# A change to a kernel

A Trainium2 kernel in raw Bass. Each change is traced through the code before it is run; then its result is given, and at the end why.

## The inputs

From the reference program:

~~~python
kernel_name = 'mk_seq_preln_d1_jaxref_r8_c625b3'
~~~

The reference program's inputs, by name, type and shape:

~~~text
L0_attn_x: float32 [4, 1024, 256]
L0_attn_Wqa: float32 [256, 64]
L0_attn_Wqb: float32 [64, 3072]
L0_attn_Wkva: float32 [256, 128]
L0_attn_Wkvb: float32 [64, 4096]
L0_attn_Wout: float32 [2048, 256]
L0_ffn_gate_w: float32 [64, 256]
L0_ffn_mask_up_w: float32 [8, 256, 8]
L0_ffn_gate_proj_w: float32 [8, 176, 256]
L0_ffn_up_proj_w: float32 [8, 176, 256]
L0_ffn_down_proj_w: float32 [8, 256, 176]
L0_ffn_inv_map: int32 [8, 8]
~~~

## The kernel

This version passes the check below. Parts that the changes do not touch are left out, as marked.

~~~python
import numpy as np
import concourse.bass as bass
from concourse import mybir
from contextlib import ExitStack
F32 = mybir.dt.float32
F32R = mybir.dt.float32r
BF16 = mybir.dt.bfloat16
I32 = mybir.dt.int32
ALU = mybir.AluOpType
ACT = mybir.ActivationFunctionType
AX = mybir.AxisListType
B, N, D = 4, 1024, 256
H, NOPE, VD, ROPE = 16, 128, 128, 64
QH = NOPE + ROPE
RANK = 64
P = 128
KC = D // P
NT = N // P
PAIRS = H // 2
SCALE = 1.0 / np.sqrt(QH)
EPS = 1e-5
NEG = -3.0e38
G, GS, I, E, TOPK = 8, 8, 176, 64, 8
GI = G * I
MC = GI // P
GU = 2 * I
QC = 512
# ... lines 28 to 36 left out
def mm(nc, out, lhsT, rhs, start, stop):
    return nc.tensor.matmul(out, lhsT, rhs, start=start, stop=stop, skip_group_check=True)
# ... lines 39 to 44 left out
def vector_waits(nc, spots, semaphore, value):
    nc.vector.wait_ge(semaphore, value)
    nc.vector.memset(spots.next(), 0.0)
def attention_weights(nc, t, ins):
    with ExitStack() as ctx:
        def sb(name, shape, dt=F32):
            return ctx.enter_context(nc.sbuf_tensor(name, shape, dt))
        def sem(name):
            return ctx.enter_context(nc.semaphore(name))
# ... lines 54 to 61 left out
        ps = ctx.enter_context(nc.psum_tensor("wps", [P, 8, 512], F32))
# ... lines 63 to 133 left out
        def _(dve):
# ... lines 135 to 153 left out
            for h in range(H):
                r = 64 * (h % 2)
                dve.wait_ge(prod_h, h + 1)
                cols = wq[:, h // 2, 0, h % 2, 64:128]
# ... lines 158 to 162 left out
def attention(nc, t, ins):
    with ExitStack() as ctx:
        def sb(name, shape, dt=F32):
            return ctx.enter_context(nc.sbuf_tensor(name, shape, dt))
        def sem(name):
            return ctx.enter_context(nc.semaphore(name))
# ... lines 169 to 181 left out
        stats, aggr = sb("stats", [P, NT, 6]), sb("aggr", [P, NT, 2])
        vareps, std, rstd = sb("vareps", [P, NT]), sb("std", [P, NT]), sb("rstd", [P, NT])
        spot_v = Spots(sb("spot_v", [1, 64]))
        xn = psb[:, 0, 0:NT * D].rearrange("p (t d) -> p t d", t=NT)
        banks = ctx.enter_context(nc.psum_tensor("aps", [P, 8, 512], F32))
# ... lines 187 to 189 left out
        x_loaded, x_stored = sem("x_loaded"), sem("x_stored")
        zeroed = sem("v_zeroed")
        st1, st2, st3, st4, st5 = (sem("stats_done"), sem("aggr_done"), sem("vareps_done"), sem("std_done"),
                                   sem("rstd_done"))
        xn_ready = sem("xn_ready")
        xT_ps, xT_h, xT_l = sem("xT_ps"), sem("xT_h"), sem("xT_l")
# ... lines 196 to 211 left out
        x2_v = t.x2_dram.rearrange("b (t p) d -> b p t d", p=P)
# ... lines 213 to 233 left out
        def plan(g):
# ... lines 235 to 239 left out
            rest = xs[2:]
# ... lines 241 to 253 left out
        def _(sp):
            with sp.Fori(0, B) as b:
                sp.wait_ge(x_stored, b * 16 + 1)
                sp.dma_start(xb[:], x_v[bass.ds(b, 1)].rearrange("a p t d -> (a p) t d")).then_inc(x_loaded, 16)
                sp.dma_start(wqs[:].bitcast(F32), t.wq_dram[0]).then_inc(wq_loaded, 16)
                with sp.Fori(0, PAIRS) as r:
                    sp.wait_ge(q_ps, b * Q_BATCH + r * 4 + 4)
                    sp.dma_start(wqs[:].bitcast(F32), t.wq_dram[bass.ds(r + 1, 1)].rearrange("a p l h c -> (a p) l h c"))\
                        .then_inc(wq_loaded, 16)
                sp.wait_ge(q_ps, b * Q_BATCH + Q_BATCH)
                sp.wait_ge(x2_ready, b * NT + NT)
                sp.dma_start(x2_v[bass.ds(b, 1)].rearrange("a p t d -> (a p) t d"), xb[:]).then_inc(x_stored, 16)
            sp.wait_ge(x_stored, 16 * B + 1)
        @block.tensor
        def _(pe):
            with pe.Fori(0, B) as b:
                for n in range(4):
                    k, g = n // 2, n % 2
                    pe.wait_ge(xn_ready, b * NT + 4 * (g + 1))
# ... lines 273 to 275 left out
                    last.then_inc(xT_ps, 1)
                pe.wait_ge(xT_l, b * 4 + 4)
# ... lines 278 to 283 left out
                for c in range(NC2):
                    project(banks[:, 4 + c, :], t.wqa, slice(0, P), c).then_inc(xq_ps, 1)
                for c in range(NC2):
                    kb = (6, 0)[c]
                    project(banks[:, kb, :], t.wk, slice(0, P), c)
                    project(banks[0:64, kb + 1, :], t.wk, slice(P, 192), c).then_inc(k_ps, 1)
                for g in range(2):
                    for i in range(4):
                        tok = slice((4 * g + i) * P, (4 * g + i + 1) * P)
# ... lines 293 to 298 left out
                def q_job(slot, q, base):
                    a, c = UNITS[q % 4]
                    if q % 4 == 0:
                        pe.wait_ge(wq_loaded, base)
# ... lines 303 to 308 left out
                def s_job(slot, v, j, qbase):
# ... lines 310 to 313 left out
                    tok = slice((4 * c + j) * P, (4 * c + j + 1) * P)
# ... lines 315 to 323 left out
                    mm(nc, sps[:, slot, i, m - P:m], t.ident_b[:], t.mask_b[:], False, True).then_inc(s_ready, 1)
# ... lines 325 to 344 left out
                with pe.Fori(0, PAIRS) as r:
# ... lines 346 to 360 left out
                    def pv_job(n):
# ... lines 362 to 367 left out
                        cols = slice(64, 192) if a == 0 else slice(0, P)
# ... lines 369 to 396 left out
                for pr in range(PAIRS):
                    pe.wait_ge(ol_rdy, b * PAIRS + pr + 1)
                    for i in range(NT):
                        tok = slice(i * P, (i + 1) * P)
# ... lines 401 to 408 left out
        def _(act):
            with act.Fori(0, B) as b:
                act.wait_ge(st3, b + 1)
                nc.scalar.activation(std[:], vareps[:], ACT.Sqrt).then_inc(st4, 1)
                for n in range(4):
                    k, g = n // 2, n % 2
                    act.wait_ge(xT_ps, b * 4 + n + 1)
                    nc.scalar.copy(qh[:, k, g * QC:(g + 1) * QC], banks[:, n, :]).then_inc(xT_h, 1)
                for c in range(NC2):
                    act.wait_ge(xq_ps, b * 2 + c + 1)
                    nc.scalar.copy(xq[:, c * QC:(c + 1) * QC], banks[:, 4 + c, :]).then_inc(xq_h, 1)
# ... lines 420 to 425 left out
                for c in range(NC2):
                    cols = slice(c * QC, (c + 1) * QC)
                    act.wait_ge(k_add, b * 2 + c + 1)
                    nc.scalar.copy(kTh[:, cols], rot1[:, c, :]).then_inc(k_high, 1)
                def q_high_job(q, qbase):
                    a, c = UNITS[q % 4]
                    act.wait_ge(q_add, qbase + q + 1)
                    nc.scalar.copy(qh[:, a, c * QC:(c + 1) * QC], rot1[:, q % 2, :]).then_inc(q_high, 1)
# ... lines 434 to 447 left out
                with act.Fori(0, PAIRS) as r:
# ... lines 449 to 452 left out
                    def high_job(n):
# ... lines 454 to 456 left out
                        nc.scalar.copy(pTh[:, n % 3, s:QC], tps[:, n % 3, s:QC]).then_inc(t_high, 1)
                    def l_job(c):
                        act.wait_ge(l_ps, obase + c + 2)
                        slot = BSLOT[("l", c, 0)]
                        nc.scalar.copy(linv_b[:, c, :], sps[:, slot, 0, :]).then_inc(l_sb, 1)
                    late = []
                    for g in range(4):
                        due = []
# ... lines 465 to 484 left out
                for pr in range(PAIRS):
                    if pr >= 2:
                        act.wait_ge(y_used, b * (PAIRS - 1) + pr - 1)
                    nc.scalar.copy(qh[:, pr % 2, :], osb[:, pr, :]).then_inc(oh_rdy, 1)
        @block.vector
        def _(dve):
            nc.vector.memset(spot_v.tensor[:], 0.0).then_inc(x_stored, 1)
# ... lines 492 to 497 left out
            with dve.Fori(0, B) as b:
                dve.wait_ge(x_loaded, b * 16 + 16)
                for i in range(NT):
                    nc.vector.bn_stats(stats[:, i, :], xb[:, i, :]).then_inc(st1, 1)
                vector_waits(nc, spot_v, st1, b * NT + NT)
                for i in range(NT):
                    nc.vector.bn_aggr(aggr[:, i, :], stats[:, i, :]).then_inc(st2, 1)
                dve.wait_ge(st2, b * NT + NT)
                nc.vector.tensor_scalar(vareps[:], aggr[:, :, 1], EPS, None, ALU.add).then_inc(st3, 1)
                dve.wait_ge(st4, b + 1)
                nc.vector.reciprocal(rstd[:], std[:]).then_inc(st5, 1)
                dve.wait_ge(st5, b + 1)
                for i in range(NT):
                    nc.vector.tensor_scalar(xn[:, i, :], xb[:, i, :], aggr[:, i, 0:1], rstd[:, i:i + 1],
                                            ALU.subtract, ALU.mult).then_inc(xn_ready, 1)
                for n in range(4):
                    k, g = n // 2, n % 2
                    dve.wait_ge(xT_h, b * 4 + n + 1)
                    cols = slice(g * QC, (g + 1) * QC)
                    nc.vector.tensor_tensor(ql[:, k, cols], banks[:, n, :], qh[:, k, cols].bitcast(F32),
                                            ALU.subtract).then_inc(xT_l, 1)
                for c in range(NC2):
                    cols = slice(c * QC, (c + 1) * QC)
                    dve.wait_ge(xq_h, b * 2 + c + 1)
                    nc.vector.tensor_tensor(xq[64:128, cols], banks[64:128, 4 + c, :], xq[64:128, cols].bitcast(F32),
                                            ALU.subtract).then_inc(xq_rdy, 1)
                for c in range(NC2):
                    cols = slice(c * QC, (c + 1) * QC)
# ... lines 526 to 528 left out
                    nc.vector.tensor_tensor(rot2[:, c, :], banks[0:64, kb + 1, :], t.sinT[:, cols],
                                            ALU.mult).then_inc(k_rot, 1)
                for g in range(2):
                    dve.wait_ge(v_h, b * 2 + g + 1)
                    nc.vector.tensor_tensor(vl[:, 4 * g:4 * g + 4, 64:128],
                                            banks[:, 2 + g, 0:256].rearrange("p (t c) -> p t c", t=4),
                                            vh[:, 4 * g:4 * g + 4, 64:128].bitcast(F32), ALU.subtract).then_inc(v_rdy, 1)
                def max_job(v, j, sbase):
# ... lines 537 to 539 left out
                    nc.vector.tensor_reduce(out=nmax[:, v % 2, j:j + 1],
                                            in_=sps[:, slot, :, :].rearrange("p b n -> p (b n)")[:, 0:PW[c][j]],
                                            axis=AX.X, op=ALU.max, negate=True).then_inc(m_ready, 1)
                def inv_job(v, sbase, rep=None):
# ... lines 544 to 546 left out
                    nc.vector.reciprocal(linv[:, v % 2, :], lsum[:, v % 2, :]).then_inc(l_inv, 1)
                def rot_job(slot, q, qbase):
                    c = UNITS[q % 4][1]
                    cols = slice(c * QC, (c + 1) * QC)
# ... lines 551 to 554 left out
                    nc.vector.tensor_tensor(rot2[:, q % 2, :], sps[0:64, slot, 1, :], t.sinT[:, cols],
                                            ALU.mult).then_inc(q_rot, 1)
# ... lines 557 to 564 left out
                with dve.Fori(0, PAIRS) as r:
# ... lines 566 to 570 left out
                    def low_job(n):
                        s = t_cols(n)
                        dve.wait_ge(t_high, tbase + n + 1)
                        nc.vector.tensor_tensor(pTl[:, n % 3, s:QC], tps[:, n % 3, s:QC],
                                                pTh[:, n % 3, s:QC].bitcast(F32), ALU.subtract).then_inc(t_low, 1)
                    def o_job(c):
                        dve.wait_ge(pv_done, tbase + sum(TU[:2 * c + 2]) + 3)
                        dve.wait_ge(l_sb, obase + c + 1)
                        nc.vector.tensor_tensor(osb[:, bass.ds(r, 1), c * QC:(c + 1) * QC]
                                                .rearrange("p a n -> p (a n)"),
                                                ops, linv_b[:, c, :], ALU.mult).then_inc(o_sb, 1)
# ... lines 582 to 597 left out
                for pr in range(PAIRS):
                    dve.wait_ge(oh_rdy, b * PAIRS + pr + 1)
                    nc.vector.tensor_tensor(ql[:, pr % 2, :], osb[:, pr, :], qh[:, pr % 2, :].bitcast(F32),
                                            ALU.subtract).then_inc(ol_rdy, 1)
                for i in range(NT):
                    dve.wait_ge(y_ready, b * NT + i + 1)
                    nc.vector.tensor_tensor(xb[:, i, :], banks[:, i, 0:D], xb[:, i, :], ALU.add).then_inc(x2_ready, 1)
        @block.gpsimd
        def _(pool):
            def split(buf, oh, ol, added, high, done, n):
# ... lines 608 to 610 left out
                nc.gpsimd.tensor_tensor(ol, rot1[:, buf, :], oh.bitcast(F32), ALU.subtract).then_inc(done, 1)
            nc.gpsimd.memset(ones[:], 1.0).then_inc(l_rep, 1)
            pool.wait_ge(l_rep, 1)
            with pool.Fori(0, B) as b:
                for c in range(NC2):
                    pool.wait_ge(k_rot, b * 2 + c + 1)
                    cols = slice(c * QC, (c + 1) * QC)
                    split(c, kTh[:, cols], kTl[:, cols], k_add, k_high, k_rdy, b * 2 + c)
                def split_job(q, qbase):
                    a, c = UNITS[q % 4]
                    cols = slice(c * QC, (c + 1) * QC)
# ... lines 622 to 625 left out
                with pool.Fori(0, PAIRS) as r:
                    qbase = pool.snap(b * Q_BATCH + r * 4)
                    ubase = pool.snap(b * (PAIRS * 4 + 1) + r * 4)
                    def rep_job(u):
# ... lines 630 to 633 left out
                        nc.gpsimd.tensor_tensor(lrep[:, :, 64 * a:64 * a + 64],
                                                linv[:, u % 2, :].unsqueeze(2).to_broadcast([P, 4, 64]),
                                                ones[:].unsqueeze(2).to_broadcast([P, 4, 64]), ALU.mult)\
                            .then_inc(l_rep, 1)
                    rbase_o = pool.snap(b * (PAIRS * 2) + r * 2 + 1)
                    rep_job(0)
                    rep_job(1)
                    rep_job(2)
                    for q in range(4, 7):
                        split_job(q, qbase)
                    rep_job(3)
# ... lines 645 to 650 stand in the diff
        def sem(name):
            return ctx.enter_context(nc.semaphore(name))
        raw = sb("f_raw", [P, 3, MC * D])
        wth, wtl = sb("wth", [P, KC, 2 * GI], F32R), sb("wtl", [P, KC, 2 * GI], F32R)
        dh, dl = sb("dh", [P, MC, D], F32R), sb("dl", [P, MC, D], F32R)
        mu_raw, mu4 = sb("mu_raw", [P, KC, G, GS]), sb("mu4", [P, KC, G, 32])
        mwh, mwl = sb("mwh", [P, GU], F32R), sb("mwl", [P, GU])
        mw = sb("mw", [P, G, GU], F32R)
        gw_raw = sb("gw_raw", [E, D])
        gwh, gwl = sb("gwh", [P, KC, E], F32R), sb("gwl", [P, KC, E], F32R)
        hl_mask, eid = sb("hl_mask", [P, 2]), sb("eid", [P, 2])
        words = ins["inv_map"].shape[0] // E
        inv_raw = sb("inv_raw", [P, words * E], I32)
# ... lines 664 to 680 stand in the diff
        act_sb = sb("act_sb", [P, 2, GI])
        aTh, aTl = sb("aTh", [P, 2, MC, P], F32R), sb("aTl", [P, 2, MC, P], F32R)
        banks = ctx.enter_context(nc.psum_tensor("fps", [P, 8, 512], F32))
        loaded, chain = sem("f_loaded"), sem("f_dve_chain")
        w_ps, w_h, w_l = sem("f_w_ps"), sem("f_w_high"), sem("f_w_low")
        mu_rdy, mw_ps, mw_h, mw_rdy = sem("mu_ready"), sem("mw_ps"), sem("mw_high"), sem("mw_ready")
        x_loaded, x_stored = sem("f_x_loaded"), sem("f_x_stored")
        st1, st2, st3, st4 = sem("f_stats_done"), sem("f_aggr_done"), sem("f_vareps_done"), sem("f_std_done")
        xn_ready, xT_ps, xT_h, xT_l = sem("f_xn_ready"), sem("f_xT_ps"), sem("f_xT_h"), sem("f_xT_l")
        lg_ps, lg_sub, lg_exp, w_sel = sem("logits_ps"), sem("logits_shifted"), sem("logits_exp"), sem("w_selected")
        wT_ps, wT_sb, fl_ps, fl_sub, fl_exp = (sem("wselT_ps"), sem("wselT_sb"), sem("flat_ps"), sem("flat_shifted"),
                                               sem("flat_exp"))
        soft_rdy, sT_ps, sT_rdy = sem("soft_ready"), sem("sT_ps"), sem("sT_ready")
        gu_ps, silu_done, a_ready = sem("gate_up_ps"), sem("silu_done"), sem("a_ready")
        aT_ps, aT_h, aT_l, y_ps, o_ready = sem("aT_ps"), sem("aT_high"), sem("aT_low"), sem("y_ps"), sem("out_ready")
        block = ctx.enter_context(nc.Block())
        LOADS = 4 + G + 4 + G
        x2_v = t.x2_dram.rearrange("b (t p) d -> b p t d", p=P)
        out_v = out.rearrange("b (t p) d -> b p t d", p=P)
        raw_w = raw[:].rearrange("p w (m d) -> p w m d", m=MC)
        raw_d = raw[:, 2, :].rearrange("p (k c) -> p k c", k=KC)
        WJOBS = [("w", w, k, m, min(4, MC - m)) for w in range(2) for k in range(KC) for m in range(0, MC, 4)]
        WJOBS += [("d", 0, 0, m, min(2, MC - m)) for m in range(0, MC, 2)]
        WJOBS += [("r", 0, 0, 0, KC)]
        def w_dest(job, hi):
            kind, w, k, m, n = job
            if kind == "w":
                return (wth if hi else wtl)[:, k, w * GI + m * P:w * GI + (m + n) * P]
            if kind == "d":
                return (dh if hi else dl)[:, m:m + n, :].rearrange("p m d -> p (m d)")
            return (gwh if hi else gwl)[:].rearrange("p k e -> p (k e)")
        def w_bank(j):
# ... lines 713 to 718 stand in the diff
                sp.dma_start(raw_w[:, w], ins[name].rearrange("g i d -> (g i) d").rearrange("(m p) d -> p m d", p=P))\
                    .then_inc(loaded, 16)
            for g in range(G):
                sp.dma_start(raw_d[:, :, g * I:(g + 1) * I],
                             ins["down_proj_w"][g].rearrange("(k p) i -> p k i", p=P)).then_inc(loaded, 16)
                sp.dma_start(mu_raw[:, :, g, :],
                             ins["mask_up_w"][g].rearrange("(k p) i -> p k i", p=P)).then_inc(loaded, 16)
            sp.dma_start(gw_raw[:], ins["gate_w"]).then_inc(loaded, 16)
# ... lines 727 to 740 stand in the diff
            pe.wait_ge(loaded, N_LOADED)
            for j, (kind, w, k, m, n) in enumerate(WJOBS):
                if j >= 6:
                    pe.wait_ge(w_l, j - 5)
                if kind == "w":
                    for i in range(n):
                        last = nc.tensor.transpose(banks[:, j % 6, i * P:(i + 1) * P],
                                                   raw_w[:, w, m + i, k * P:(k + 1) * P], t.ident[:])
                elif kind == "d":
                    for i in range(n):
                        for kk in range(KC):
                            last = nc.tensor.transpose(banks[:, j % 6, i * D + kk * P:i * D + (kk + 1) * P],
# ... lines 753 to 760 left out
            for q in range(2):
                for gg in range(4):
                    g = 4 * q + gg
                    n = 0
                    for k in range(KC):
                        for part in (wth, wtl):
                            rhs = part[:, k, :].bitcast(F32).rearrange("p (w c) -> p w c", w=2)[:, :, g * I:(g + 1) * I]
                            last = mm(nc, banks[32 * gg:32 * gg + 32, 6 + q, 0:GU].rearrange("p (w c) -> p w c", w=2),
# ... lines 769 to 816 stand in the diff
                    mm(nc, ps, sT[:, g // 4, tok], mw[:, g, :], True, False)
                    for k in range(KC):
                        for j, (x, w) in enumerate(((xTh, wth), (xTh, wtl), (xTl, wth))):
                            last = mm(nc, ps2, x[:, k, tok], cols(w, k), False, k == KC - 1 and j == 2)
                    last.then_inc(gu_ps, 1)
                def transposes(i):
                    pe.wait_ge(a_ready, b * (NT * G) + (i + 1) * G)
# ... lines 824 to 830 left out
                def down(i):
                    if i >= 1:
                        pe.wait_ge(o_ready, b * NT + i)
                    pe.wait_ge(aT_l, b * (NT * 3) + 3 * i + 3)
                    for m in range(MC):
                        for j, (a, w) in enumerate(((aTh, dh), (aTh, dl), (aTl, dh))):
                            last = mm(nc, banks[:, 7, 0:D], a[:, i % 2, m, :], w[:, m, :],
                                      m == 0 and j == 0, m == MC - 1 and j == 2)
                    last.then_inc(y_ps, 1)
                for i in range(NT + 1):
                    for g in range(G):
                        if i < NT:
                            gate_up(i, g)
                        if i >= 1 and g == 2:
# ... lines 845 to 850 stand in the diff
                act.wait_ge(w_ps, j + 1)
                nc.scalar.copy(w_dest(job, True), w_bank(j)).then_inc(w_h, 1)
            for q in range(2):
                act.wait_ge(mw_ps, q + 1)
# ... lines 855 to 877 stand in the diff
                        if i >= 2 and q == 0:
                            act.wait_ge(y_ps, b * NT + i - 1)
                        n = min(4, MC - 4 * q)
                        nc.scalar.copy(aTh[:, i % 2, 4 * q:4 * q + n, :].rearrange("p m n -> p (m n)"),
                                       banks[:, 4 + q, 0:n * P]).then_inc(aT_h, 1)
# ... lines 883 to 899 stand in the diff
            nc.vector.tensor_scalar(inv_n[:], inv_f[:], 0.0, float(E), ALU.is_lt, ALU.mult).then_inc(chain, 1)
            dve.wait_ge(chain, 2)
            nc.vector.tensor_tensor(inv_f[:], inv_f[:], inv_n[:], ALU.add).then_inc(chain, 1)
            dve.wait_ge(chain, 3)
            for h in range(2):
                nc.vector.tensor_scalar(onehot[:, h, :], inv_f[:], eid[:, h:h + 1], None, ALU.is_equal)
            for j, job in enumerate(WJOBS):
                dve.wait_ge(w_h, j + 1)
                nc.vector.tensor_tensor(w_dest(job, False), w_bank(j), w_dest(job, True).bitcast(F32),
                                        ALU.subtract).then_inc(w_l, 1)
            for q in range(2):
                dve.wait_ge(mw_h, q + 1)
                nc.vector.tensor_tensor(mwl[:], banks[:, 6 + q, 0:GU], mwh[:].bitcast(F32), ALU.subtract).then_inc(chain, 1)
                dve.wait_ge(chain, 4 + 2 * q)
                nc.vector.tensor_scalar(mwl[:], mwl[:], hl_mask[:, 1:2], None, ALU.mult).then_inc(chain, 1)
                dve.wait_ge(chain, 5 + 2 * q)
                for gg in range(4):
                    rows = slice(32 * gg, 32 * gg + 32)
                    last = nc.vector.scalar_tensor_tensor(out=mw[rows, 4 * q + gg, :], in0=mwh[rows, :].bitcast(F32),
                                                          scalar=hl_mask[rows, 0:1], in1=mwl[rows, :],
# ... lines 920 to 992 stand in the diff
                        n = min(4, MC - 4 * q)
                        nc.vector.tensor_tensor(aTl[:, i % 2, 4 * q:4 * q + n, :].rearrange("p m n -> p (m n)"),
                                                banks[:, 4 + q, 0:n * P],
                                                aTh[:, i % 2, 4 * q:4 * q + n, :].rearrange("p m n -> p (m n)").bitcast(F32),
                                                ALU.subtract).then_inc(aT_l, 1)
# ... lines 998 to 1006 stand in the diff
                            low(i - 1)
                        if i >= 1 and g == 7:
# ... lines 1009 to 1014 stand in the diff
    with ExitStack() as ctx:
        t = Shared()
        t.wq_dram = nc.dram_tensor("wq_scratch", [PAIRS + 1, P, 2, 2, 192], F32, kind="Internal").ap()
        t.x2_dram = nc.dram_tensor("x2_scratch", [B, N, D], F32, kind="Internal").ap()
        t.ident = ctx.enter_context(nc.sbuf_tensor("ident", [P, P], F32))
        with ExitStack() as at:
            def sb(name, shape, dt=F32):
                return at.enter_context(nc.sbuf_tensor(name, shape, dt))
            t.ident_b, t.mask_b = sb("ident_b", [P, P], BF16), sb("mask_b", [P, P], BF16)
            t.cosT, t.sinT = sb("cosT", [P, N]), sb("sinT", [64, N])
            t.wk = sb("wk", [P, 2, KC, 192], F32R)
# ... lines 1026 to 1063 left out
~~~

## The check

Each version is built for the chip and then run in the instruction-level simulator with its race detector on. The run must end, and the outputs must be finite and agree with the reference within bounds. A version can fail by a data race, a semaphore race, a deadlock, NaN or inf, wrong values, a read of memory that it has not written, or a refusal by the build. The simulator fills memory that was never written with NaN and refuses most reads of bytes that still belong to an earlier tile.

## Change 1, to the kernel above

~~~diff
--- before.py
+++ after.py
@@ -645,6 +645,7 @@
                     split_job(7, qbase)
 def ffn(nc, t, ins, out):
     NG = B
+    HT, HN = NT // 2, N // 2
     with ExitStack() as ctx:
         def sb(name, shape, dt=F32):
             return ctx.enter_context(nc.sbuf_tensor(name, shape, dt))
@@ -664,17 +665,17 @@
         inv_f, inv_n, onehot = sb("inv_f", [P, E]), sb("inv_n", [P, E]), sb("onehot", [P, 2, E])
         x2 = sb("x2", [P, NT, D])
         spot_v = Spots(sb("f_spot_v", [1, 64]))
-        xn = raw[:, 0, 0:NT * D].rearrange("p (t d) -> p t d", t=NT)
+        xn = raw[:, 0, 0:HT * D].rearrange("p (t d) -> p t d", t=HT)
         xTh, xTl = sb("f_xTh", [P, KC, N], F32R), sb("f_xTl", [P, KC, N], F32R)
-        stats, aggr = sb("f_stats", [P, NT, 6]), sb("f_aggr", [P, NT, 2])
-        vareps, std, rstd = sb("f_vareps", [P, NT]), sb("f_std", [P, NT]), sb("f_rstd", [P, NT])
-        r1, r8 = sb("r1", [P, NT]), sb("r8", [P, NT * G])
-        lg, sc, rest, wsel = (raw[:, 1, n * NT * E:(n + 1) * NT * E].rearrange("p (t e) -> p t e", t=NT)
+        stats, aggr = sb("f_stats", [P, HT, 6]), sb("f_aggr", [P, HT, 2])
+        vareps, std, rstd = sb("f_vareps", [P, HT]), sb("f_std", [P, HT]), sb("f_rstd", [P, HT])
+        r1, r8 = sb("r1", [P, HT]), sb("r8", [P, HT * G])
+        lg, sc, rest, wsel = (raw[:, 1, n * HT * E:(n + 1) * HT * E].rearrange("p (t e) -> p t e", t=HT)
                               for n in range(4))
-        top = sb("top", [P, NT, 8])
-        wselT = sb("wselT", [P, 4, P])
-        soft_h = sb("soft_h", [P, NT * G, GS], F32R)
-        sst = raw[:, 2, 0:NT * G * 32].rearrange("p (m s) -> p m s", s=32)
+        top = sb("top", [P, HT, 8])
+        wselT = sb("wselT", [P, 2, P])
+        soft_h = sb("soft_h", [P, HT * G, GS], F32R)
+        sst = raw[:, 2, 0:HT * G * 32].rearrange("p (m s) -> p m s", s=32)
         sT = sb("sT", [P, 2, N], F32R)
         mass = sb("mass", [P, NT, G])
         sg = sb("sg", [P, 4, I])
@@ -713,6 +714,13 @@
             kind, _, _, _, n = WJOBS[j]
             width = n * (P if kind == "w" else D if kind == "d" else E)
             return banks[:, j % 6, 0:width]
+        WINDOW = (4, 42)
+        PE_AT = {5: 0, 7: 1, 9: 2, 16: 3, 18: 4, 23: 5, 25: 6}
+        ACT_AT = {2: 0, 5: 1, 7: 2, 11: 3, 16: 4, 20: 5, 23: 6, 25: 7}
+        DVE_AT = {0: 0, 1: 1, 3: 2, 5: 3, 7: 4, 10: 5, 12: 6, 13: 7, 14: 8, 18: 9, 19: 10, 21: 11, 22: 12}
+        def due(at, n, h):
+            return at.get(n - WINDOW[1 - h])
+        assert WINDOW[0] + max(ACT_AT) < HT * G and WINDOW[1] + max(ACT_AT) < (NT + 1) * G
         @block.sync
         def _(sp):
             for w, name in ((0, "gate_proj_w"), (1, "up_proj_w")):
@@ -727,14 +735,24 @@
             sp.dma_start(hl_mask[:], ins["hl_mask"]).then_inc(loaded, 16)
             sp.dma_start(eid[:], ins["eid"]).then_inc(loaded, 16)
             sp.dma_start(inv_raw[:], ins["inv_map"].partition_broadcast(P)).then_inc(loaded, 16)
-            with sp.Fori(0, NG) as b:
-                sp.wait_ge(x_stored, b * (16 * NT) + 1)
-                sp.dma_start(x2[:], x2_v[bass.ds(b, 1)].rearrange("a p t d -> (a p) t d")).then_inc(x_loaded, 16)
-                for i in range(NT):
-                    sp.wait_ge(o_ready, b * NT + i + 1)
-                    sp.dma_start(out_v[bass.ds(b, 1), :, i, :].rearrange("a p d -> (a p) d"), x2[:, i, :])\
-                        .then_inc(x_stored, 16)
-            sp.wait_ge(x_stored, B * 16 * NT + 1)
+            def load(b, h):
+                sp.dma_start(x2[:, HT * h:HT * (h + 1), :],
+                             x2_v[bass.ds(b, 1), :, HT * h:HT * (h + 1), :].rearrange("a p t d -> (a p) t d"))\
+                    .then_inc(x_loaded, 16)
+            def store(b, h):
+                sp.wait_ge(o_ready, b * NT + HT * (h + 1))
+                sp.dma_start(out_v[bass.ds(b, 1), :, HT * h:HT * (h + 1), :].rearrange("a p t d -> (a p) t d"),
+                             x2[:, HT * h:HT * (h + 1), :]).then_inc(x_stored, 16)
+            load(0, 0)
+            load(0, 1)
+            with sp.Fori(0, NG - 1) as b:
+                for h in range(2):
+                    store(b, h)
+                    sp.wait_ge(x_stored, b * 32 + 16 * (h + 1))
+                    load(b + 1, h)
+            for h in range(2):
+                store(NG - 1, h)
+            sp.wait_ge(x_stored, 32 * NG)
         N_LOADED = 16 * (2 + 2 * G + 4)
         @block.tensor
         def _(pe):
@@ -769,48 +787,58 @@
                                       mu4[:, k, g, :], rhs, n == 0, n == 3)
                             n += 1
                 last.then_inc(mw_ps, 1)
-            with pe.Fori(0, NG) as b:
-                for n in range(4):
-                    k, g = n // 2, n % 2
-                    pe.wait_ge(xn_ready, b * NT + 4 * (g + 1))
-                    for i in range(4):
-                        last = nc.tensor.transpose(banks[:, n, i * P:(i + 1) * P],
-                                                   xn[:, 4 * g + i, k * P:(k + 1) * P], t.ident[:])
+            pe.wait_ge(mw_rdy, 2)
+            def router(b, h, part):
+                H = 2 * b + h
+                bank = banks[:, 3, :]
+                if part in (0, 1):
+                    k = part
+                    if k == 0:
+                        pe.wait_ge(xn_ready, H * HT + HT)
+                    else:
+                        pe.wait_ge(xT_l, H * 2 + 1)
+                    for i in range(HT):
+                        last = nc.tensor.transpose(bank[:, i * P:(i + 1) * P], xn[:, i, k * P:(k + 1) * P], t.ident[:])
                     last.then_inc(xT_ps, 1)
-                pe.wait_ge(xT_l, b * 4 + 4)
-                for i in range(NT):
-                    tok = slice(i * P, (i + 1) * P)
-                    for k in range(KC):
-                        for n, (x, w) in enumerate(((xTh, gwh), (xTh, gwl), (xTl, gwh))):
-                            last = mm(nc, banks[:, 4, i * E:(i + 1) * E], x[:, k, tok], w[:, k, :],
-                                      k == 0 and n == 0, k == KC - 1 and n == 2)
-                last.then_inc(lg_ps, 1)
-                pe.wait_ge(w_sel, b + 1)
-                for i in range(4):
-                    last = nc.tensor.transpose(banks[:, 5, i * P:(i + 1) * P],
-                                               wsel[:, 2 * i:2 * i + 2, :].rearrange("p t e -> p (t e)"), t.ident[:])
-                last.then_inc(wT_ps, 1)
-                pe.wait_ge(wT_sb, b + 1)
-                for i in range(NT):
-                    last = mm(nc, banks[:, 6, i * E:(i + 1) * E], wselT[:, i // 2, :], onehot[:, i % 2, :], True, True)
-                last.then_inc(fl_ps, 1)
-                pe.wait_ge(soft_rdy, b * 4 + 4)
-                for n in range(4):
-                    q, hh = n // 2, n % 2
-                    for i in range(4):
-                        tile = 4 * hh + i
-                        src = sst[:, tile * G + 4 * q:tile * G + 4 * q + 4, :].rearrange("p g s -> p (g s)")
-                        last = nc.tensor.transpose(banks[:, (7, 0, 1, 2)[n], i * P:(i + 1) * P], src, t.ident[:])
+                elif part == 2:
+                    pe.wait_ge(xT_l, H * 2 + 2)
+                    for i in range(HT):
+                        tok = slice(h * HN + i * P, h * HN + (i + 1) * P)
+                        for k in range(KC):
+                            for n, (x, w) in enumerate(((xTh, gwh), (xTh, gwl), (xTl, gwh))):
+                                last = mm(nc, bank[:, i * E:(i + 1) * E], x[:, k, tok], w[:, k, :],
+                                          k == 0 and n == 0, k == KC - 1 and n == 2)
+                    last.then_inc(lg_ps, 1)
+                elif part == 3:
+                    pe.wait_ge(w_sel, H + 1)
+                    for i in range(HT // 2):
+                        last = nc.tensor.transpose(bank[:, i * P:(i + 1) * P],
+                                                   wsel[:, 2 * i:2 * i + 2, :].rearrange("p t e -> p (t e)"), t.ident[:])
+                    last.then_inc(wT_ps, 1)
+                elif part == 4:
+                    pe.wait_ge(wT_sb, H + 1)
+                    for i in range(HT):
+                        last = mm(nc, bank[:, i * E:(i + 1) * E], wselT[:, i // 2, :], onehot[:, i % 2, :], True, True)
+                    last.then_inc(fl_ps, 1)
+                elif part in (5, 6):
+                    q = part - 5
+                    if q == 0:
+                        pe.wait_ge(soft_rdy, H * 4 + 4)
+                    else:
+                        pe.wait_ge(sT_rdy, H * 2 + 1)
+                    for i in range(HT):
+                        src = sst[:, i * G + 4 * q:i * G + 4 * q + 4, :].rearrange("p g s -> p (g s)")
+                        last = nc.tensor.transpose(bank[:, i * P:(i + 1) * P], src, t.ident[:])
                     last.then_inc(sT_ps, 1)
-                pe.wait_ge(sT_rdy, b * 4 + 4)
-                if True:
-                    pe.wait_ge(mw_rdy, 2)
+            def group(b, more):
                 def gate_up(i, g):
                     n = i * G + g
-                    if n >= 4:
-                        pe.wait_ge(a_ready, b * (NT * G) + n - 3)
+                    if i % HT == 0 and g == 0:
+                        pe.wait_ge(sT_rdy, b * 4 + 2 * (i // HT) + 2)
+                    if n >= 3:
+                        pe.wait_ge(a_ready, b * (NT * G) + n - 2)
                     tok = slice(i * P, (i + 1) * P)
-                    ps = banks[:, g % 4, 0:GU]
+                    ps = banks[:, n % 3, 0:GU]
                     ps2 = ps.rearrange("p (w c) -> p w c", w=2)
                     def cols(w, k):
                         return w[:, k, :].rearrange("p (w c) -> p w c", w=2)[:, :, g * I:(g + 1) * I]
@@ -845,6 +873,13 @@
                             transposes(i - 1)
                         if i >= 1 and g == 5:
                             down(i - 1)
+                        for h in range(0 if more else 1, 2):
+                            router(b + 1 - h, h, due(PE_AT, i * G + g, h))
+            for part in range(7):
+                router(0, 0, part)
+            with pe.Fori(0, NG - 1) as b:
+                group(b, True)
+            group(NG - 1, False)
         @block.scalar
         def _(act):
             for j, job in enumerate(WJOBS):
@@ -855,23 +890,29 @@
                 if q >= 1:
                     act.wait_ge(mw_rdy, q)
                 nc.scalar.copy(mwh[:], banks[:, 6 + q, 0:GU]).then_inc(mw_h, 1)
-            with act.Fori(0, NG) as b:
-                act.wait_ge(st3, b + 1)
-                nc.scalar.activation(std[:], vareps[:], ACT.Sqrt).then_inc(st4, 1)
-                for n in range(4):
-                    k, g = n // 2, n % 2
-                    act.wait_ge(xT_ps, b * 4 + n + 1)
-                    nc.scalar.copy(xTh[:, k, g * QC:(g + 1) * QC], banks[:, n, :]).then_inc(xT_h, 1)
-                act.wait_ge(lg_sub, b + 1)
-                nc.scalar.activation(sc, lg, ACT.Exp).then_inc(lg_exp, 1)
-                act.wait_ge(wT_ps, b + 1)
-                nc.scalar.copy(wselT[:].rearrange("p a n -> p (a n)"), banks[:, 5, :]).then_inc(wT_sb, 1)
-                act.wait_ge(fl_sub, b + 1)
-                nc.scalar.activation(sc, lg, ACT.Exp).then_inc(fl_exp, 1)
-                for n in range(4):
-                    q, hh = n // 2, n % 2
-                    act.wait_ge(sT_ps, b * 4 + n + 1)
-                    nc.scalar.copy(sT[:, q, hh * QC:(hh + 1) * QC], banks[:, (7, 0, 1, 2)[n], :]).then_inc(sT_rdy, 1)
+            def router(b, h, part):
+                H = 2 * b + h
+                bank = banks[:, 3, :]
+                cols = slice(h * HN, (h + 1) * HN)
+                if part == 0:
+                    act.wait_ge(st3, H + 1)
+                    nc.scalar.activation(std[:], vareps[:], ACT.Sqrt).then_inc(st4, 1)
+                elif part in (1, 2):
+                    act.wait_ge(xT_ps, H * 2 + part)
+                    nc.scalar.copy(xTh[:, part - 1, cols], bank).then_inc(xT_h, 1)
+                elif part == 3:
+                    act.wait_ge(lg_sub, H + 1)
+                    nc.scalar.activation(sc, lg, ACT.Exp).then_inc(lg_exp, 1)
+                elif part == 4:
+                    act.wait_ge(wT_ps, H + 1)
+                    nc.scalar.copy(wselT[:].rearrange("p a n -> p (a n)"), bank[:, 0:HT // 2 * P]).then_inc(wT_sb, 1)
+                elif part == 5:
+                    act.wait_ge(fl_sub, H + 1)
+                    nc.scalar.activation(sc, lg, ACT.Exp).then_inc(fl_exp, 1)
+                elif part in (6, 7):
+                    act.wait_ge(sT_ps, H * 2 + part - 5)
+                    nc.scalar.copy(sT[:, part - 6, cols], bank).then_inc(sT_rdy, 1)
+            def group(b, more):
                 def high(i):
                     for q in range(3):
                         act.wait_ge(aT_ps, b * (NT * 3) + 3 * i + q + 1)
@@ -883,17 +924,25 @@
                 for i in range(NT + 1):
                     for g in range(G):
                         if i < NT:
-                            act.wait_ge(gu_ps, b * (NT * G) + i * G + g + 1)
-                            nc.scalar.activation(sg[:, g % 4, :], banks[:, g % 4, 0:I], ACT.Silu)\
+                            n = i * G + g
+                            act.wait_ge(gu_ps, b * (NT * G) + n + 1)
+                            nc.scalar.activation(sg[:, g % 4, :], banks[:, n % 3, 0:I], ACT.Silu)\
                                 .then_inc(silu_done, 1)
                         if i >= 1 and g == 2:
                             high(i - 1)
+                        for h in range(0 if more else 1, 2):
+                            router(b + 1 - h, h, due(ACT_AT, i * G + g, h))
+            for part in range(8):
+                router(0, 0, part)
+            with act.Fori(0, NG - 1) as b:
+                group(b, True)
+            group(NG - 1, False)
         @block.vector
         def _(dve):
             dve.wait_ge(loaded, N_LOADED)
             for c in range(4):
                 nc.vector.tensor_copy(mu4[:, :, :, c * GS:(c + 1) * GS], mu_raw[:]).then_inc(mu_rdy, 1)
-            nc.vector.memset(spot_v.tensor[:], 0.0).then_inc(x_stored, 1)
+            nc.vector.memset(spot_v.tensor[:], 0.0)
             nc.vector.memset(mw[:].bitcast(F32), 0.0)
             nc.vector.tensor_copy(inv_f[:], inv_raw[:].rearrange("p (e w) -> p e w", w=words)[:, :, 0]).then_inc(chain, 1)
             dve.wait_ge(chain, 1)
@@ -920,73 +969,92 @@
                                                           op0=ALU.mult, op1=ALU.add)
                 last.then_inc(mw_rdy, 1)
             CH0, CHB = 7, 13
-            with dve.Fori(0, NG) as b:
-                base = dve.snap(b * CHB)
-                count = [0]
+            def router(b, h, part):
+                H = 2 * b + h
+                bank = banks[:, 3, :]
+                tiles = slice(HT * h, HT * (h + 1))
+                done = {2: 0, 5: 1, 6: 2, 7: 5, 8: 6, 9: 7, 10: 8, 11: 10}
+                count = [done.get(part, 0)]
                 def step(ins_, wait=dve.wait_ge):
                     count[0] += 1
                     ins_.then_inc(chain, 1)
-                    wait(chain, base + CH0 + count[0])
+                    wait(chain, H * CHB + CH0 + count[0])
                 def apart(semaphore, value):
                     vector_waits(nc, spot_v, semaphore, value)
-                dve.wait_ge(x_loaded, b * 16 + 16)
-                for i in range(NT):
-                    nc.vector.bn_stats(stats[:, i, :], x2[:, i, :]).then_inc(st1, 1)
-                vector_waits(nc, spot_v, st1, b * NT + NT)
-                for i in range(NT):
-                    nc.vector.bn_aggr(aggr[:, i, :], stats[:, i, :]).then_inc(st2, 1)
-                dve.wait_ge(st2, b * NT + NT)
-                nc.vector.tensor_scalar(vareps[:], aggr[:, :, 1], EPS, None, ALU.add).then_inc(st3, 1)
-                dve.wait_ge(st4, b + 1)
-                step(nc.vector.reciprocal(rstd[:], std[:]))
-                for i in range(NT):
-                    nc.vector.tensor_scalar(xn[:, i, :], x2[:, i, :], aggr[:, i, 0:1], rstd[:, i:i + 1],
-                                            ALU.subtract, ALU.mult).then_inc(xn_ready, 1)
-                for n in range(4):
-                    k, g = n // 2, n % 2
-                    dve.wait_ge(xT_h, b * 4 + n + 1)
-                    cols = slice(g * QC, (g + 1) * QC)
-                    nc.vector.tensor_tensor(xTl[:, k, cols], banks[:, n, :], xTh[:, k, cols].bitcast(F32),
+                if part == 0:
+                    dve.wait_ge(x_loaded, H * 16 + 16)
+                    for i in range(HT):
+                        nc.vector.bn_stats(stats[:, i, :], x2[:, HT * h + i, :]).then_inc(st1, 1)
+                elif part == 1:
+                    vector_waits(nc, spot_v, st1, H * HT + HT)
+                    for i in range(HT):
+                        nc.vector.bn_aggr(aggr[:, i, :], stats[:, i, :]).then_inc(st2, 1)
+                    dve.wait_ge(st2, H * HT + HT)
+                    nc.vector.tensor_scalar(vareps[:], aggr[:, :, 1], EPS, None, ALU.add).then_inc(st3, 1)
+                elif part == 2:
+                    dve.wait_ge(st4, H + 1)
+                    step(nc.vector.reciprocal(rstd[:], std[:]))
+                    for i in range(HT):
+                        nc.vector.tensor_scalar(xn[:, i, :], x2[:, HT * h + i, :], aggr[:, i, 0:1], rstd[:, i:i + 1],
+                                                ALU.subtract, ALU.mult).then_inc(xn_ready, 1)
+                elif part in (3, 4):
+                    k, cols = part - 3, slice(h * HN, (h + 1) * HN)
+                    dve.wait_ge(xT_h, H * 2 + k + 1)
+                    nc.vector.tensor_tensor(xTl[:, k, cols], bank, xTh[:, k, cols].bitcast(F32),
                                             ALU.subtract).then_inc(xT_l, 1)
-                dve.wait_ge(lg_ps, b + 1)
-                lg_v = banks[:, 4, :].rearrange("p (t e) -> p t e", t=NT)
-                step(nc.vector.tensor_reduce(out=r1[:], in_=lg_v, axis=AX.X, op=ALU.max))
-                nc.vector.tensor_tensor(lg, lg_v, r1[:].unsqueeze(2).to_broadcast([P, NT, E]), ALU.subtract)\
-                    .then_inc(lg_sub, 1)
-                dve.wait_ge(lg_exp, b + 1)
-                step(nc.vector.tensor_reduce(out=r1[:], in_=sc, axis=AX.X, op=ALU.add))
-                step(nc.vector.reciprocal(r1[:], r1[:]))
-                step(nc.vector.tensor_tensor(sc, sc, r1[:].unsqueeze(2).to_broadcast([P, NT, E]), ALU.mult), apart)
-                for i in range(NT):
-                    last = nc.vector.max(out=top[:, i, :], in_=sc[:, i, :])
-                step(last, apart)
-                for i in range(NT):
-                    last = nc.vector.match_replace(out=rest[:, i, :], in_to_replace=top[:, i, :], in_values=sc[:, i, :],
-                                                   imm_value=0.0)
-                step(last)
-                nc.vector.tensor_tensor(wsel, sc, rest, ALU.subtract).then_inc(w_sel, 1)
-                dve.wait_ge(fl_ps, b + 1)
-                fl = banks[:, 6, :].rearrange("p (m s) -> p m s", s=GS)
-                lgf = lg.rearrange("p t (g s) -> p (t g) s", s=GS)
-                scf = sc.rearrange("p t (g s) -> p (t g) s", s=GS)
-                nc.vector.tensor_reduce(out=mass[:].rearrange("p t g -> p (t g)"), in_=fl, axis=AX.X, op=ALU.add)
-                step(nc.vector.tensor_scalar(lgf, fl, 0.0, -1.0e9, ALU.is_equal, ALU.mult))
-                step(nc.vector.tensor_tensor(lgf, fl, lgf, ALU.add))
-                step(nc.vector.tensor_reduce(out=r8[:], in_=lgf, axis=AX.X, op=ALU.max))
-                nc.vector.tensor_tensor(lgf, lgf, r8[:].unsqueeze(2).to_broadcast([P, NT * G, GS]), ALU.subtract)\
-                    .then_inc(fl_sub, 1)
-                dve.wait_ge(fl_exp, b + 1)
-                step(nc.vector.tensor_reduce(out=r8[:], in_=scf, axis=AX.X, op=ALU.add))
-                step(nc.vector.reciprocal(r8[:], r8[:]))
-                step(nc.vector.tensor_tensor(scf, scf, r8[:].unsqueeze(2).to_broadcast([P, NT * G, GS]), ALU.mult))
-                assert count[0] == CHB, count
-                nc.vector.tensor_copy(soft_h[:], scf).then_inc(soft_rdy, 1)
-                dve.wait_ge(soft_rdy, b * 4 + 1)
-                nc.vector.tensor_copy(sst.rearrange("p m (r h s) -> p m r h s", r=2, h=2)[:, :, :, 0, :],
-                                      soft_h[:].bitcast(F32).unsqueeze(2).to_broadcast([P, NT * G, 2, GS])).then_inc(soft_rdy, 1)
-                for r in range(2):
-                    nc.vector.tensor_tensor(sst[:, :, (2 * r + 1) * GS:(2 * r + 2) * GS], scf, soft_h[:].bitcast(F32),
-                                            ALU.subtract).then_inc(soft_rdy, 1)
+                elif part == 5:
+                    dve.wait_ge(lg_ps, H + 1)
+                    lg_v = bank[:, 0:HT * E].rearrange("p (t e) -> p t e", t=HT)
+                    step(nc.vector.tensor_reduce(out=r1[:], in_=lg_v, axis=AX.X, op=ALU.max))
+                    nc.vector.tensor_tensor(lg, lg_v, r1[:].unsqueeze(2).to_broadcast([P, HT, E]), ALU.subtract)\
+                        .then_inc(lg_sub, 1)
+                elif part == 6:
+                    dve.wait_ge(lg_exp, H + 1)
+                    step(nc.vector.tensor_reduce(out=r1[:], in_=sc, axis=AX.X, op=ALU.add))
+                    step(nc.vector.reciprocal(r1[:], r1[:]))
+                    step(nc.vector.tensor_tensor(sc, sc, r1[:].unsqueeze(2).to_broadcast([P, HT, E]), ALU.mult), apart)
+                elif part == 7:
+                    for i in range(HT):
+                        last = nc.vector.max(out=top[:, i, :], in_=sc[:, i, :])
+                    step(last, apart)
+                elif part == 8:
+                    for i in range(HT):
+                        last = nc.vector.match_replace(out=rest[:, i, :], in_to_replace=top[:, i, :],
+                                                       in_values=sc[:, i, :], imm_value=0.0)
+                    step(last)
+                    nc.vector.tensor_tensor(wsel, sc, rest, ALU.subtract).then_inc(w_sel, 1)
+                elif part in (9, 10, 11):
+                    fl = bank[:, 0:HT * E].rearrange("p (m s) -> p m s", s=GS)
+                    lgf = lg.rearrange("p t (g s) -> p (t g) s", s=GS)
+                    scf = sc.rearrange("p t (g s) -> p (t g) s", s=GS)
+                    if part == 9:
+                        dve.wait_ge(fl_ps, H + 1)
+                        nc.vector.tensor_reduce(out=mass[:, tiles, :].rearrange("p t g -> p (t g)"), in_=fl,
+                                                axis=AX.X, op=ALU.add)
+                        step(nc.vector.tensor_scalar(lgf, fl, 0.0, -1.0e9, ALU.is_equal, ALU.mult))
+                    elif part == 10:
+                        step(nc.vector.tensor_tensor(lgf, fl, lgf, ALU.add))
+                        step(nc.vector.tensor_reduce(out=r8[:], in_=lgf, axis=AX.X, op=ALU.max))
+                        nc.vector.tensor_tensor(lgf, lgf, r8[:].unsqueeze(2).to_broadcast([P, HT * G, GS]),
+                                                ALU.subtract).then_inc(fl_sub, 1)
+                    else:
+                        dve.wait_ge(fl_exp, H + 1)
+                        step(nc.vector.tensor_reduce(out=r8[:], in_=scf, axis=AX.X, op=ALU.add))
+                        step(nc.vector.reciprocal(r8[:], r8[:]))
+                        step(nc.vector.tensor_tensor(scf, scf, r8[:].unsqueeze(2).to_broadcast([P, HT * G, GS]),
+                                                     ALU.mult))
+                        assert count[0] == CHB, count
+                elif part == 12:
+                    scf = sc.rearrange("p t (g s) -> p (t g) s", s=GS)
+                    nc.vector.tensor_copy(soft_h[:], scf).then_inc(soft_rdy, 1)
+                    dve.wait_ge(soft_rdy, H * 4 + 1)
+                    nc.vector.tensor_copy(sst.rearrange("p m (r h s) -> p m r h s", r=2, h=2)[:, :, :, 0, :],
+                                          soft_h[:].bitcast(F32).unsqueeze(2).to_broadcast([P, HT * G, 2, GS]))\
+                        .then_inc(soft_rdy, 1)
+                    for r in range(2):
+                        nc.vector.tensor_tensor(sst[:, :, (2 * r + 1) * GS:(2 * r + 2) * GS], scf,
+                                                soft_h[:].bitcast(F32), ALU.subtract).then_inc(soft_rdy, 1)
+            def group(b, more):
                 def low(i):
                     for q in range(3):
                         dve.wait_ge(aT_h, b * (NT * 3) + 3 * i + q + 1)
@@ -998,9 +1066,10 @@
                 for i in range(NT + 1):
                     for g in range(G):
                         if i < NT:
-                            dve.wait_ge(silu_done, b * (NT * G) + i * G + g + 1)
+                            n = i * G + g
+                            dve.wait_ge(silu_done, b * (NT * G) + n + 1)
                             nc.vector.scalar_tensor_tensor(out=act_sb[:, i % 2, g * I:(g + 1) * I],
-                                                           in0=banks[:, g % 4, I:GU], scalar=mass[:, i, g:g + 1],
+                                                           in0=banks[:, n % 3, I:GU], scalar=mass[:, i, g:g + 1],
                                                            in1=sg[:, g % 4, :], op0=ALU.mult, op1=ALU.mult)\
                                 .then_inc(a_ready, 1)
                         if i >= 1 and g == 2:
@@ -1009,6 +1078,13 @@
                             dve.wait_ge(y_ps, b * NT + i)
                             nc.vector.tensor_tensor(x2[:, i - 1, :], banks[:, 7, 0:D], x2[:, i - 1, :], ALU.add)\
                                 .then_inc(o_ready, 1)
+                        for h in range(0 if more else 1, 2):
+                            router(b + 1 - h, h, due(DVE_AT, i * G + g, h))
+            for part in range(13):
+                router(0, 0, part)
+            with dve.Fori(0, NG - 1) as b:
+                group(b, True)
+            group(NG - 1, False)
 class Shared:
     pass
 def build(nc, ins, out):
~~~

### Trace

1. The diff in order.
- `HT, HN = 4, 512`.
- `xn`, `stats`, `aggr`, `vareps`, `std`, `rstd`, `r1`, `r8`, `lg/sc/rest/wsel`, `top`, `wselT`, `soft_h` and `sst` shrink to half a batch. `mass`, `xTh`, `xTl`, `sT` and `x2` stay whole.
- Schedule tables and `due` are added.
- Sync: half-batch `load` and `store` replace the old loop, on `x_loaded`, `x_stored` and `o_ready`.
- Tensor: `router` parts 0–6 all in bank 3; `gate_up` moves from `g % 4` to `n % 3`; the loop becomes a prologue, three trips and a tail.
- Scalar: router parts 0–7, Silu on bank `n % 3`.
- Vector: the memset loses its `x_stored` increment; router parts 0–12; `scalar_tensor_tensor` on bank `n % 3`.

2. Shapes. Each of `lg/sc/rest/wsel` takes 4·64 = 256 columns, so the four end at 1024 of the 1408 in `raw[:, 1]`. `sst` takes 4·8·32 = 1024 of 1408. `wselT` holds 2·128 = 256 columns and `bank[:, 0:HT // 2 * P]` is 256. The views fit, and storage falls.

3. Schedule. `due` subtracts `WINDOW[1 - h]`, so h = 1 starts at n = 4 with `router(b, 1)` and h = 0 at n = 42 with `router(b + 1, 0)`. The last parts are at offset 25: n = 29, before tile 4 at n = 32, and n = 67 of 71. A `None` part matches no branch.

4. Can the in-order queues lock? By offset: Vector 0, 1 raise `st3`; Scalar 2 raises `st4`; Vector 3 raises `xn_ready`; Tensor 5, Scalar 5, Vector 5; Tensor 7, Scalar 7, Vector 7; Tensor 9, Vector 10, Scalar 11, Vector 12, 13, 14; Tensor 16, Scalar 16; Tensor 18, Vector 18, 19; Scalar 20; Vector 21, 22; Tensor 23, Scalar 23; Tensor 25, Scalar 25. Every wait points to a lower offset, or to the same one in the direction Tensor, Scalar, Vector. `gate_up` waits for the Vector result of n − 3. `high`, `low` and `down` keep that direction too. No cycle in the printed code.

5. Is bank 3 overwritten early? Tensor part 1 waits `xT_l` H·2+1, after Scalar's copy and Vector's subtraction. Part 3 waits `w_sel`, after the logits reads. Part 4 waits `wT_sb`; part 5 waits `soft_rdy` H·4+4, after Vector's last read of `fl`; part 6 waits `sT_rdy` H·2+1. Before the next half, `gate_up` waits `sT_rdy` b·4+2 at tile 0 and b·4+4 at tile 4, which are 2H+2. Weight job 15, the last in bank 3, is covered by `mw_rdy` 2, raised after Vector's weight reads. Closed.

6. Banks 0–2: n = 3 reuses bank 0 and waits `a_ready` 1, the reader of n = 0. n = 63 waits 61, the reader of n = 60. At a group's end `transposes(7)` waits for all 64. The `sg` slot n % 4 is safe, since `gu_ps` for n implies `a_ready` for n − 3. Accumulation: the Trainium skill's PSUM page says `first_mm` clears bits in its own bank's quadrants only, and the gate-up groups lie in banks other than 3.

7. Do whole tensors lose live data? `xTh[:, :, 0:512]` is rewritten after Tensor issues part 0 at n = 47, past tile 3's `gate_up` at n ≤ 31; matmuls complete in order. `xTl` follows via `xT_h`, and `sT` via `sT_ps`. `mass` tiles 0–3 are rewritten at n = 60, their last read being n = 31; tiles 4–7 are written at n = 22 and read from n = 32. Each is held.

8. The chain counts: parts 2, 5, 6, 7, 8, 9, 10 and 11 end at 1, 2, 5, 6, 7, 8, 10 and 13, matching `done` and `CHB = 13`. The prologue's base is 7: three increments, then two per q. `soft_rdy` gets four per half. Agrees.

9. `x_stored`. The removed increment paired with the removed `+ 1`. Now `store(b, 0)` is followed at once by a wait for b·32+16, and `store(b, 1)` by b·32+32; only the last two stores overlap, and their wait is for the full 128. No partial count is used.

10. `x_loaded`, steady state. `load(b + 1, 0)` needs `o_ready` b·8+4, raised at n = 39, and Vector waits for it at n = 42. Could `load(b + 1, 1)` already be in flight there? It needs `o_ready` b·8+8, raised by Vector at n = 71, after that wait. So for H = 2, value 48 can only be met by the third load. Closed.

11. `x_loaded`, start. The sync queue issues `load(0, 0)` and `load(0, 1)` back to back with no wait between. Each does `.then_inc(x_loaded, 16)` on the same semaphore. In the prologue, Vector part 0 with H = 0 does `dve.wait_ge(x_loaded, H * 16 + 16)`, which is 16 while up to 32 increments are outstanding. Does anything order the second load behind this wait? `o_ready` and `x_stored` appear only after both loads. Vector's earlier waits are on `loaded`, `w_h`, `mw_h` and `chain`, which do not involve the second load. Nothing orders it.

12. Can queue order rescue that wait? The Trainium skill's DMA page says completion is not FIFO per issuing engine, and that two DMAs in flight on one semaphore can fill an earlier one's count with the later one's engine completions. So 16 may be made of, say, 9 from `load(0, 0)` and 7 from `load(0, 1)`, or entirely of the second. Then `bn_stats` on `x2[:, 0, :]` starts before its bytes have landed. H = 1 waits for 32, the full total, and is sound. The old code had one load in flight per wait, so this exposure is new.

13. Forecast. The slots, banks, chain counts and queue order hold. The fault met first is the threshold of 16 on `x_loaded`, which either of two unordered loads can satisfy. Its structure exists on every schedule, although actual stale data would depend on timing. A detector would therefore be expected to report the semaphore wait. The remaining chance of passing is that the simulator treats same-queue loads as finishing in order.

Verdict before the run: it fails with a semaphore race (chance of passing: 27 in 100).

### Result

The version failed with a semaphore race.

~~~text
SemaphoreRace: DVE (I-5480) waits for semaphore $164 f_x_loaded >= 16, which can be met by SP (I-2278) (incremented it to 16) and also by SP (I-2279) (incremented it to 32): on hardware the wait may pass after either.
~~~

## Trying a fix

Step 11 found this fault: `f_x_loaded` is `x_loaded`, SP I-2278 and I-2279 are `load(0, 0)` and `load(0, 1)`, and the DVE wait for 16 is part 0 at H = 0. A repair must order the second load's increments after the first's, without making it wait for any `o_ready`.

~~~diff
--- before.py
+++ after.py
@@ -745,4 +745,5 @@
                              x2[:, HT * h:HT * (h + 1), :]).then_inc(x_stored, 16)
             load(0, 0)
+            sp.wait_ge(x_loaded, 16)
             load(0, 1)
             with sp.Fori(0, NG - 1) as b:
~~~

The second load is now issued only after all 16 increments of the first, so 16 can come from the first load alone. Later loads follow `o_ready` values that Vector raises after its waits for 32, 48 and so on. The new wait depends on a DMA already issued, so it adds no deadlock. The dropped `x_stored` increment is no loss: the chain wait for 1 orders the spot memset. What remains is a hidden fault behind the first. Chance of passing: 86 in 100.

The patched version passed the check.

The run confirms that the wait between the two first loads closes the race, and no second fault showed; the patched version was not run on a chip. The patch cures the fault but adds more order than needed: the second load now starts only after the first has landed, so their overlap is lost. A semaphore for each half would keep it, so ordering the second load's increments after the first's is one repair and not, as the try put it, a must. The loop's own order needed no change.

## Why change 1 failed

The rule comes from the message and from the Trainium skill's DMA page: two DMAs in flight on one semaphore can fill each other's count. Before the change, the sync loop had one load in a trip, and the next one waited for all the stores of the batch before it.

A chip could be harmed too: that page reports stale partitions from this pattern. That was not run here.

The trace in hindsight. The forecast was right. Step 11 decided it, and step 12 supplied the rule. Step 2 has a wrong number: `raw` is declared `[P, 3, MC * D]`, so `raw[:, 1]` and `raw[:, 2]` hold 11·256 = 2816 columns each, not 1408. The views fit all the same. Step 12 goes too far with "entirely of the second": both loads cover 128 partitions and so run on all 16 engines, and by the DMA page an engine's increment lands only after its earlier writes, so its increment for the second load follows its increment for the first. A mix such as 9 and 7 is possible and is enough for the fault. Step 13's doubt, whether the simulator takes same-queue loads as finishing in order, is settled by the message, which says the wait "may pass after either". Step 10 holds: the patched version keeps the same order of stores and loads in the loop, and it passed. Steps 4 to 9 are consistent with the patched version, which leaves the banks, chain counts and `x_stored` waits as they were.

To carry over. When several DMAs raise one semaphore, check for each wait on it that every increment it does not count is ordered after the wait, or after the increments that it counts. Where neither holds, add that order, wait for the total of all increments that may be outstanding, or give each DMA its own semaphore.
